# A change to a kernel

A Trainium2 kernel in raw Bass. Each change is traced through the code before it is run; then its result is given, and at the end why.

## The inputs

The reference program's inputs, by name, type and shape:

~~~text
x: float32 [6250, 64]
src: int32 [206250]
dst: int32 [206250]
edge_attr_32: float32 [206250, 32]
L0_gnn_W1: float32 [160, 64]
L0_gnn_b1: float32 [64]
L0_gnn_W2: float32 [64, 64]
L0_gnn_b2: float32 [64]
L0_gnn_Wa1: float32 [160, 64]
L0_gnn_ba1: float32 [64]
L0_gnn_Wa2: float32 [64, 1]
L0_gnn_ba2: float32 [1]
L0_gnn_Wu1: float32 [128, 64]
L0_gnn_bu1: float32 [64]
L0_gnn_Wu2: float32 [64, 64]
L0_gnn_bu2: float32 [64]
~~~

## The kernel

This version passes the check below. Parts that the changes do not touch are left out, as marked.

~~~python
import concourse.bass as bass
from concourse import mybir
from contextlib import ExitStack
N_EDGES = 206250
EDGE_TILES = 20
F32 = mybir.dt.float32
I32 = mybir.dt.int32
ALU = mybir.AluOpType
ACT = mybir.ActivationFunctionType
AX = mybir.AxisListType
def build(nc, x, src, dst, dst_row, efT, W1, b1, W2, b2, Wa1, ba1, Wa2, ba2, Wu1, bu1, Wu2, bu2, out):
    N, D = x.shape
    DE, C = efT.shape
    U = W2.shape[0]
    E = N_EDGES
    P = 128
    H2 = 2 * U
    U1 = U + 1
    TG = EDGE_TILES
    GE = TG * P
    NG = -(-C // GE)
    LAST = NG - 1
    TQ = 4
    NQ = TG // TQ
    TL = (C - LAST * GE) // P
    DUP = C - E
    WIN = P - DE
    NT = -(-N // P)
    NP = NT * P
    LT = N - (NT - 1) * P
    NBT = 4
    NB = NT // NBT
    NPAIR = (NT + 1) // 2
    UT = 8
    UB = NT // UT
    RING = 6
    ACT_ODD = 6
# ... lines 38 to 40 left out
    PIECES = [(0, 4 * NBT), (4 * NBT, 8 * NBT), (8 * NBT, NT)]
    EPS = 1e-5
    LOW = -3.0e38
    p_tab = nc.dram_tensor("p_tab", (N, H2), F32).ap()
    q_tab = nc.dram_tensor("q_tab", (N, H2), F32).ap()
    ctx = ExitStack()
    with ctx:
        def sb(name, shape, dt=F32):
            return ctx.enter_context(nc.sbuf_tensor(name, shape, dt))
        def sem(name):
            return ctx.enter_context(nc.semaphore(name))
        def flat(t):
            return t[:].rearrange("p a b -> p (a b)")
        ident = sb("ident", [P, P])
        iota = sb("iota", [P, P])
        row_no = sb("row_no", [P, 1])
        ones = sb("ones", [P, P])
# ... lines 58 to 63 left out
        ba2c = sb("ba2c", [P, 1])
# ... lines 65 to 80 left out
        bad = sb("bad", [P, 3])
# ... lines 82 to 87 left out
        bad1 = sb("bad1", [1, 4])
        flag = sb("flag", [1, 1], I32)
        src_all = sb("src_all", [P, C // P], I32)
        src_i = sb("src_i", [P, TG], I32)
        dst_g = sb("dst_g", [P, TG], I32)
        dst_b = sb("dst_b", [WIN, TG * P], I32)
        rel = sb("rel", [P, C // P])
        rel_g = sb("rel_g", [P, 2, TG])
        q_win = sb("q_win", [P, 2, H2])
        p_rows = sb("p_rows", [P, 2, TG * H2])
        hot = sb("hot", [P, TG * WIN])
        comb = sb("comb", [P, 2, TG * P])
        s2 = sb("s2", [P, 2, TG, 2 * U1])
        prod = sb("prod", [P, 3 * TQ, U])
        lg = sb("lg", [P, TG])
        lgb = sb("lgb", [P, TG])
        pmax = sb("pmax", [P, 1])
        gmax = sb("gmax", [1, 1])
        neg_max = sb("neg_max", [P, NG])
        fade = sb("fade", [P, 2])
        v = sb("v", [P, TG, U1])
        acc = sb("acc", [U1, NP])
        ref = sb("ref", [U1, NP])
        zall = sb("zall", [P, 1])
        rz = sb("rz", [P, 1])
        s2_all = s2[:].rearrange("p a t u -> p (a t u)")
        dst_i = s2_all[:, 0:C // P].bitcast(I32)
        rows = s2_all[:, C // P:C // P + RING * NBT * H2].rearrange("p (a t u) -> p a t u", a=RING, t=NBT)
# ... lines 116 to 120 left out
        bank = [ctx.enter_context(nc.psum_tensor(f"bank{i}", [P, 512], F32)) for i in range(8)]
        ps_z = bank[0:NQ]
        ps_small = bank[5]
        ps_part = bank[6]
# ... lines 125 to 137 left out
            sem(n) for n in ("xc_ok", "sq_ok", "std_ok", "ww_done", "ww_ok", "scale_ok"))
        x_ld = [sem(f"x_ld{h}") for h in range(len(PIECES))]
        (base_ok, baseB_done, baseB_ok, var_ok, hn_ok, hT_done, h_ok, p_done, p_act, p_dve, q_done, q_ok) = (
            sem(n) for n in ("base_ok", "baseB_done", "baseB_ok", "var_ok", "hn_ok", "hT_done", "h_ok",
                             "p_done", "p_act", "p_dve", "q_done", "q_ok"))
        row_st = [sem(f"row_st{i}") for i in range(RING)]
        ef_ld = [sem("ef_ld0"), sem("ef_ld1")]
        src_ld = [sem("src_ld0"), sem("src_ld1")]
        dst_ld, dst_b_ld = sem("dst_ld"), sem("dst_b_ld")
        win_ld = [sem("win_ld0"), sem("win_ld1")]
        gath = [[sem(f"gath{a}{q}") for q in range(NQ)] for a in range(2)]
        (row_ok, rel_ok, hot_ok, abs_ok, comb_ok) = (sem(n) for n in ("row_ok", "rel_ok", "hot_ok", "abs_ok", "comb_ok"))
        (z_done, z_ok, silu_ok, s_ok, lg_ok, pmax_ok, maxT_done, gmax_ok, maxB_done, negm_ok) = (
            sem(n) for n in ("z_done", "z_ok", "silu_ok", "s_ok", "lg_ok", "pmax_ok", "maxT_done",
                             "gmax_ok", "maxB_done", "negm_ok"))
        (w_ok, wm_ok, v_ok, part_done, acc_ok, ref_ok) = (
            sem(n) for n in ("w_ok", "wm_ok", "v_ok", "part_done", "acc_ok", "ref_ok"))
        (bad_ok, misfit_ok, flag_ok) = (sem(n) for n in ("bad_ok", "misfit_ok", "flag_ok"))
        (ws_ok, zp_ok, refx_ok, scaled_ok, zall_done, zall_ok, rz_ok) = (
            sem(n) for n in ("ws_ok", "zp_ok", "refx_ok", "scaled_ok", "zall_done", "zall_ok", "rz_ok"))
        (u_done, su_ok, y_done, y_ok) = (
            sem(n) for n in ("u_done", "su_ok", "y_done", "y_ok"))
        out_st = [sem("out_st0"), sem("out_st1")]
        (g_start, g_ld, g_gath, g_z, g_zok, g_th, g_pmax, g_maxT, g_gmax, g_maxB, g_negm, g_w, g_v, g_hot, g_part,
         g_acc, g_step) = (
            sem("g_" + n) for n in ("start", "ld", "gath", "z", "zok", "th", "pmax", "maxT", "gmax", "maxB", "negm",
                                    "w", "v", "hot", "part", "acc", "step"))
        turn = sem("turn")
        g_acc0, g_dve, g_silu, g_rel = sem("g_acc0"), sem("g_dve"), sem("g_silu"), sem("g_rel")
        g_zp, g_zall, g_zsum, g_rz, g_scale = (sem("g_" + n) for n in ("zp", "zall", "zsum", "rz", "scale"))
        def wait(eng, s, n):
            if not (isinstance(n, int) and n <= 0):
                eng.wait_ge(s, n)
        def groups(eng, body):
            for g in range(NG):
                body(g, g % 2)
        def tiles_of(b):
            return NBT if b < NB else 1
        def units(b):
            return UT if b < UB else 1
        def rows_of(b):
            return P if b < UB else U
        def by_act(b):
            return 2 * max(0, min(b + 1, ACT_ODD)) + max(0, b + 1 - ACT_ODD)
        def by_dve(b):
            return max(0, min(b + 1, NB) - ACT_ODD)
        def written_before(i):
            return 16 * (i // RING)
        def rows_stored(eng, fills):
            for k in range(RING):
                eng.wait_ge(row_st[k], 16 * len(range(k, fills, RING)))
        def is_last(g):
            return isinstance(g, int) and g == LAST
        def following(g):
            return tuple(g + k if not isinstance(g, int) or g + k <= LAST else None for k in (1, 2))
        def tiles(g):
            return TL if is_last(g) else TG
        def per(a, g, n):
            return (g - a) * (n // 2) + n
        def halves(t):
            return t.rearrange("p (t h u) -> p t h u", t=TQ, h=2)
        def silu_rows(a, q):
            return s2[:, a, q * TQ:(q + 1) * TQ, :].rearrange("p t (h u) -> p t h u", h=2)[:, :, :, 0:U]
        def load_window(eng, g, a):
            node = eng.value_load(base_i[0:1, bass.ds(g, 1)], min_val=0, max_val=N - WIN)
            eng.dma_start(q_win[0:WIN, a, :], q_tab[bass.ds(node, WIN), :]).then_inc(win_ld[a], 16)
        def load_ef(eng, g, a, s):
            T = tiles(g)
            eng.dma_start(comb[WIN:P, a, 0:T * P], efT[:, bass.ds(g * GE, T * P)]).then_inc(s, 16)
        def load_dst_b(eng, g):
            T = tiles(g)
            eng.dma_start(dst_b[:, 0:T * P], dst_row[:, bass.ds(g * GE, T * P)].broadcast_to([WIN, T * P])).then_inc(dst_b_ld, 16)
        x_t = x[0:(NT - 1) * P, :].rearrange("(t p) d -> p t d", p=P)
        p_t = p_tab[0:(NT - 1) * P, :].rearrange("(t p) d -> p t d", p=P)
        q_t = q_tab[0:(NT - 1) * P, :].rearrange("(t p) d -> p t d", p=P)
        out_t = out[0:(NT - 1) * P, :].rearrange("(t p) d -> p t d", p=P)
        WS = 16 * (2 * 2 + 4 + 2 + 3 + 1 + 4)
# ... lines 215 to 248 left out
            def store_rows(tab, tab_t, b, i):
                if b < NB:
                    sp.dma_start(tab_t[:, b * NBT:(b + 1) * NBT, :], rows[:, i % RING, :, :]).then_inc(row_st[i % RING], 16)
                else:
                    sp.dma_start(tab[(NT - 1) * P:N, :], rows[0:LT, i % RING, 0, :]).then_inc(row_st[i % RING], 16)
# ... lines 254 to 269 left out
            def load_group(g, a):
                nxt2 = following(g)[1]
                if nxt2 is not None:
                    sp.wait_ge(abs_ok, 2 * g + 4)
                    load_dst_b(sp, nxt2)
                    sp.wait_ge(z_done, (g + 1) * NQ)
                    load_ef(sp, nxt2, a, ef_ld[a])
                    load_window(sp, nxt2, a)
# ... lines 278 to 287 left out
        def _(pool):
# ... lines 289 to 304 left out
            def gather(g, a):
                if g < 2:
                    pool.wait_ge(src_ld[g], 16)
                for q in range(tiles(g) // TQ):
                    if not (isinstance(g, int) and g < 2):
                        pool.wait_ge(z_ok, (g - 2) * NQ + q + 1)
                    for t in range(q * TQ, (q + 1) * TQ):
                        pool.indirect_dma_start(p_rows[:, a, t * H2:(t + 1) * H2], None, p_tab,
                                                bass.IndirectOffsetOnAxis(src_all[:, g * TG + t:g * TG + t + 1], 0)).then_inc(gath[a][q], 16)
# ... lines 314 to 316 left out
            with pool.If(misfit == 1):
                nc.gpsimd.iota(tile0[:], [[P, NT]], base=0, channel_multiplier=0,
                               allow_small_or_imprecise_dtypes=True).then_inc(g_step, 1)
                def gather_all(g):
                    pool.wait_ge(g_start, g + 1)
                    pool.dma_start(dst_g[:, 0:tiles(g)], dst[:, bass.ds(g * TG, tiles(g))]).then_inc(g_ld, 16)
                    pool.dma_start(src_i[:, 0:tiles(g)], src[:, bass.ds(g * TG, tiles(g))]).then_inc(g_ld, 16)
                    load_ef(pool, g, 0, g_ld)
                    pool.wait_ge(g_ld, (g + 1) * 48)
                    pool.sem_inc(turn, 1)
                    for t in range(tiles(g)):
                        pool.indirect_dma_start(p_rows[:, 0, t * H2:(t + 1) * H2], None, p_tab,
                                                bass.IndirectOffsetOnAxis(src_i[:, t:t + 1], 0)).then_inc(g_gath, 16)
                        pool.indirect_dma_start(p_rows[:, 1, t * H2:(t + 1) * H2], None, q_tab,
                                                bass.IndirectOffsetOnAxis(dst_g[:, t:t + 1], 0)).then_inc(g_gath, 16)
                gather_all(0)
                with pool.Fori(1, LAST) as g:
# ... lines 334 to 336 left out
        def _(act):
            t0, t1 = PIECES[1]
            act.dma_start(x_sb[:, t0:t1, :], x_t[:, t0:t1, :]).then_inc(x_ld[1], 16)
            for j in range(2):
                half = slice(j * D, (j + 1) * D)
                act.dma_start(w_p[half, 0:U], W1[0:D, :]).then_inc(w_ld, 16)
                act.dma_start(w_p[half, U:H2], Wa1[0:D, :]).then_inc(w_ld, 16)
                act.dma_start(w_q[half, 0:U], W1[D:2 * D, :]).then_inc(w_ld, 16)
                act.dma_start(w_q[half, U:H2], Wa1[D:2 * D, :]).then_inc(w_ld, 16)
            act.wait_ge(const_ok, 1)
            nc.scalar.activation(rz[:], ones[:, 0:1], ACT.Sqrt)
            def square(h):
                ts = slice(*PIECES[h])
                act.wait_ge(xc_ok, h + 1)
                nc.scalar.activation(sq[:, ts, :], xc[:, ts, :], ACT.Square).then_inc(sq_ok, 1)
            def root(count, t0, t1):
                act.wait_ge(var_ok, count)
                nc.scalar.activation(stat[:, 3, t0:t1], stat[:, 0, t0:t1], ACT.Sqrt).then_inc(std_ok, 1)
            def node_rows(b):
                act.wait_ge(hT_done, b + 1)
                n = (tiles_of(b) + 1) // 2 * P
                nc.scalar.activation(hP[:, 2 * b * P:2 * b * P + n], ps_hT[b % 2][:, 0:n], ACT.Relu).then_inc(h_ok, 1)
            def take_p(b):
                act.wait_ge(p_done, b + 1)
                wait(act, row_st[b % RING], written_before(b))
                for j in range(min(2 if b < ACT_ODD else 1, tiles_of(b))):
                    n = (tiles_of(b) + 1) // 2
                    nc.scalar.activation(rows[:, b % RING, j:tiles_of(b):2, :], ps_p[b % 2][j][:, 0:n * H2].rearrange("p (k u) -> p k u", u=H2),
                                         ACT.Copy).then_inc(p_act, 1)
# ... lines 366 to 377 left out
            HALF = [(0, 2 * TQ * P), (2 * TQ * P, TG * P)]
            def one_hot_abs(g, a, k):
                c0, c1 = HALF[k][0], min(HALF[k][1], tiles(g) * P)
                if k == 0:
                    act.wait_ge(dst_b_ld, 16 * (g + 1))
                    wait(act, z_done, (g - 1) * NQ)
                nc.scalar.activation(comb[0:WIN, a, c0:c1], dst_b[:, c0:c1], ACT.Abs, bias=row_of[0:WIN, bass.ds(g, 1)]).then_inc(abs_ok, 1)
            def one_hot_relu(g, a, k):
                c0, c1 = HALF[k][0], min(HALF[k][1], tiles(g) * P)
                act.wait_ge(abs_ok, 2 * g + k + 1)
                nc.scalar.activation(comb[0:WIN, a, c0:c1], comb[0:WIN, a, c0:c1], ACT.Relu, scale=-1.0, bias=ones[0:WIN, 0:1]).then_inc(comb_ok, 1)
            act.wait_ge(row_ok, 1)
            for g in range(2):
                for k in range(2):
                    one_hot_abs(g, g, k)
                    one_hot_relu(g, g, k)
            nc.scalar.activation(ref[:], ones[0:U1, 0:1].broadcast_to([U1, NP]), ACT.Copy, scale=LOW).then_inc(low_ok, 1)
            def weights(g, a):
                act.wait_ge(negm_ok, g + 1)
                nm = neg_max[:, bass.ds(g, 1)]
                act.sem_inc(turn, 1)
                nc.scalar.activation(ps_w[:, 0:tiles(g)], lgb[:, 0:tiles(g)], ACT.Exp, bias=nm).then_inc(w_ok, 1)
                if not (isinstance(g, int) and g == 0):
                    nc.scalar.activation(fade[:, a:a + 1], neg_max[:, bass.ds(g - 1, 1)], ACT.Exp, scale=-1.0, bias=nm).then_inc(w_ok, 1)
                else:
                    nc.scalar.activation(fade[:, a:a + 1], row_no[:], ACT.Exp).then_inc(w_ok, 1)
            def group(g, a):
                nxt2 = following(g)[1]
                if is_last(g):
                    weights(g - 1, 1 - a)
                for q in range(tiles(g) // TQ):
                    act.wait_ge(z_ok, g * NQ + q + 1)
                    nc.scalar.activation(silu_rows(a, q), halves(ps_z[q][:]), ACT.Silu).then_inc(silu_ok, 1)
                    if q == 2:
                        if g > 0 and not is_last(g):
                            weights(g - 1, 1 - a)
                        if nxt2 is not None:
                            one_hot_abs(nxt2, a, 0)
                    if q == 3 and nxt2 is not None:
                        one_hot_relu(nxt2, a, 0)
                    if q == 4 and nxt2 is not None:
                        one_hot_abs(nxt2, a, 1)
                        one_hot_relu(nxt2, a, 1)
            groups(act, group)
            weights(LAST, 0)
            act.wait_ge(ref_ok, 2 * LAST + 1)
            act.wait_ge(low_ok, 3)
            for b in range(UB + 1):
                c = slice(b * UT * P, (b * UT + units(b)) * P)
                nc.scalar.activation(ref[:, c], ref[:, c], ACT.Exp, bias=last_neg[0:U1, :]).then_inc(refx_ok, 1)
            act.wait_ge(flag_ok, 1)
            misfit = act.value_load(flag[0:1, 0:1], min_val=0, max_val=1)
            with act.If(misfit == 1):
                def group_any(g):
                    for q in range(tiles(g) // TQ):
                        act.wait_ge(g_zok, g * NQ + q + 1)
                        nc.scalar.activation(silu_rows(0, q), halves(ps_z[q % 2][:]), ACT.Silu).then_inc(g_th, 1)
                    act.wait_ge(g_negm, g + 1)
                    nc.scalar.activation(ps_w[:, 0:tiles(g)], lgb[:, 0:tiles(g)], ACT.Exp, bias=neg_max[:, 1:2]).then_inc(g_w, 1)
                    nc.scalar.activation(fade[:, 0:1], neg_max[:, 0:1], ACT.Exp, scale=-1.0, bias=neg_max[:, 1:2]).then_inc(g_w, 1)
                group_any(0)
                with act.Fori(1, LAST) as g:
                    group_any(g)
                group_any(LAST)
            for b in range(UB + 1):
                n = (units(b) + 1) // 2 * P
                act.wait_ge(u_done, b + 1)
                wait(act, y_done, b - 1)
                nc.scalar.activation(su[0:rows_of(b), b % 2, 0:n], ps_u[b % 5][0:rows_of(b), 0:n], ACT.Silu, bias=bu1c[0:rows_of(b), :]).then_inc(su_ok, 1)
        @block.tensor
        def _(pe):
            pe.wait_ge(ident_ok, 1)
            pe.wait_ge(w_ld, 128)
            def transpose_rows(b):
                pe.wait_ge(hn_ok, min(b // NBT, 2) + 1)
                wait(pe, h_ok, b - 1)
                for k in range((tiles_of(b) + 1) // 2):
                    pair = xc[:, 4 * b + 2 * k:4 * b + 2 * k + 2, :].rearrange("p t d -> p (t d)")
                    last = nc.tensor.transpose(ps_hT[b % 2][:, k * P:(k + 1) * P], pair, ident[:])
                last.then_inc(hT_done, 1)
            def table_rows(b, w, done):
                for t in range(tiles_of(b)):
                    k, half = t // 2, slice(t % 2 * D, (t % 2 + 1) * D)
                    last = nc.tensor.matmul(ps_p[b % 2][t % 2][:, k * H2:(k + 1) * H2], hP[half, (2 * b + k) * P:(2 * b + k + 1) * P], w[half, :],
                                            start=True, stop=True)
                last.then_inc(done, 1)
            transpose_rows(0)
            for b in range(NB + 1):
                if b < NB:
                    transpose_rows(b + 1)
                pe.wait_ge(h_ok, b + 1)
                wait(pe, p_act, by_act(b - 2))
                wait(pe, p_dve, by_dve(b - 2))
                table_rows(b, w_p, p_done)
                if b == 9:
                    pe.wait_ge(base_ok, 1)
                    nc.tensor.matmul(ps_small[:, 0:NG], ones[0:1, :], base_f[:], start=True, stop=True).then_inc(baseB_done, 1)
            for b in range(NB + 1):
                if b == 0:
                    pe.wait_ge(p_act, by_act(NB))
                    pe.wait_ge(p_dve, by_dve(NB))
                wait(pe, q_ok, b - 1)
                table_rows(b, w_q, q_done)
            pe.wait_ge(w_ld2, WS)
            pe.wait_ge(baseB_ok, 1)
            nc.tensor.transpose(ps_ww[0:U, 0:U1], w2e[:], ident[0:U1, 0:U1]).then_inc(ww_done, 1)
            pe.wait_ge(ww_ok, 1)
            nc.tensor.matmul(ps_ww[0:U1, 0:U], w2T[:], wu1a[:], start=True, stop=True).then_inc(ww_done, 1)
            pe.wait_ge(ww_ok, 2)
            pe.wait_ge(q_ok, NB + 1)
            def zmm(g, a, q):
                if q == 0:
                    pe.wait_ge(ef_ld[a], per(a, g, 16))
                    pe.wait_ge(win_ld[a], per(a, g, 16))
                wait(pe, silu_ok, (g - 1) * NQ + q + 1)
                if q in (0, 2):
                    pe.wait_ge(comb_ok, 2 * g + 1 + q // 2)
                for t in range(q * TQ, (q + 1) * TQ):
                    last = nc.tensor.matmul(ps_z[q][:, (t % TQ) * H2:(t % TQ + 1) * H2], comb[:, a, t * P:(t + 1) * P], q_win[:, a, :],
                                            start=True, stop=True)
                last.then_inc(z_done, 1)
            def sums(g):
                pe.wait_ge(v_ok, g + 1)
                pe.wait_ge(hot_ok, 2 * g + 2)
                wait(pe, acc_ok, g)
                T = tiles(g)
                for t in range(T):
                    last = nc.tensor.matmul(ps_part[0:U1, 0:WIN], v[:, t, :], hot[:, t * WIN:(t + 1) * WIN], start=(t == 0), stop=(t == T - 1))
                last.then_inc(part_done, 1)
            def column_max(g):
                pe.wait_ge(pmax_ok, g + 1)
                if g == 1:
                    pe.wait_ge(bad_ok, 1)
                    nc.tensor.transpose(ps_small[0:1, P:2 * P], bad[:, 2:3], ident[:])
                nc.tensor.transpose(ps_small[0:1, 0:P], pmax[:], ident[:]).then_inc(maxT_done, 1)
            def spread_max(g):
                pe.wait_ge(gmax_ok, g + 1)
                nc.tensor.matmul(ps_small[:, 0:1], ones[0:1, :], gmax[:], start=True, stop=True).then_inc(maxB_done, 1)
            def group(g, a):
                nxt = following(g)[0]
                late = not (isinstance(g, int) and g == 0)
                quarters = range(tiles(nxt) // TQ) if nxt is not None else []
                if late:
                    column_max(g - 1)
                for q in [q for q in (0,) if q in quarters]:
                    zmm(nxt, 1 - a, q)
                if late:
                    spread_max(g - 1)
                for q in [q for q in (1, 2, 3, 4) if q in quarters]:
                    zmm(nxt, 1 - a, q)
                if late:
                    sums(g - 1)
            def own_part(b):
                n = (units(b) + 1) // 2 * P
                wait(pe, su_ok, b - 4)
                nc.tensor.matmul(ps_u[b % 5][0:rows_of(b), 0:n], wu1d[:, 0:rows_of(b)], hP[:, b * UT // 2 * P:b * UT // 2 * P + n], start=True, stop=False)
            for q in range(NQ):
                zmm(0, 0, q)
            groups(pe, group)
            pe.wait_ge(silu_ok, (LAST - 1) * NQ + 5)
            own_part(0)
            own_part(1)
            column_max(LAST)
            spread_max(LAST)
            pe.wait_ge(zp_ok, 1)
            pe.wait_ge(silu_ok, LAST * NQ + TL // TQ)
            nc.tensor.matmul(ps_zall, ones[:], zp[:], start=True, stop=True).then_inc(zall_done, 1)
            sums(LAST)
            pe.wait_ge(flag_ok, 1)
            misfit = pe.value_load(flag[0:1, 0:1], min_val=0, max_val=1)
            with pe.If(misfit == 1):
                def group_any(g):
                    pe.wait_ge(g_ld, (g + 1) * 48)
                    T = tiles(g)
                    for q in range(T // TQ):
                        wait(pe, g_zok, g * NQ + q - 1)
                        pe.sem_inc(turn, 1)
                        for t in range(q * TQ, (q + 1) * TQ):
# ... lines 556 to 558 left out
                    pe.wait_ge(g_pmax, g + 1)
                    nc.tensor.transpose(ps_small[0:1, 0:P], pmax[:], ident[:]).then_inc(g_maxT, 1)
                    pe.wait_ge(g_gmax, g + 1)
                    nc.tensor.matmul(ps_small[:, 0:1], ones[0:1, :], gmax[:], start=True, stop=True).then_inc(g_maxB, 1)
                    pe.wait_ge(g_v, g + 1)
                    def tile_sums(i):
                        pe.wait_ge(g_hot, i + 1)
                        for t in range(T):
                            last = nc.tensor.matmul(ps_part[0:U1, 0:P], v[:, t, :], hot_g[:, t, :], start=(t == 0), stop=(t == T - 1))
                        last.then_inc(g_part, 1)
# ... lines 569 to 575 left out
                pe.wait_ge(g_zp, 1)
                nc.tensor.matmul(ps_zall, ones[:], zp[:], start=True, stop=True).then_inc(g_zall, 1)
                pe.wait_ge(g_scale, 1)
            pe.wait_ge(scale_ok, 1)
            def aggregate(b):
                n = (units(b) + 1) // 2
                pe.wait_ge(scaled_ok, b + 1)
                for j in range(min(2, units(b))):
                    cols = acc[:, b * UT * P:(b * UT + units(b)) * P].rearrange("p (t n) -> p t n", n=P)[:, j::2, :]
                    last = nc.tensor.matmul(ps_u[b % 5][j * U:(j + 1) * U, 0:n * P].rearrange("p (t n) -> p t n", n=P), wws[:], cols,
                                            start=False, stop=True)
                last.then_inc(u_done, 1)
            def new_rows(b):
                pe.wait_ge(su_ok, b + 1)
                wait(pe, y_ok, b - 1)
                for k in range((units(b) + 1) // 2):
                    n = D * min(2, units(b) - 2 * k)
                    last = nc.tensor.matmul(ps_y[b % 2][:, k * P:k * P + n], su[0:n, b % 2, k * P:(k + 1) * P], wu2d[0:n, 0:n], start=True, stop=True)
                last.then_inc(y_done, 1)
# ... lines 595 to 603 left out
        def _(dve):
            steps = [0]
            def chain(ins):
                steps[0] += 1
                ins.then_inc(dve_step, 1)
                dve.wait_ge(dve_step, steps[0])
            var, std, inv, t1, t2, scale = (stat[:, i, :] for i in (0, 3, 4, 1, 2, 5))
            def centre(h):
                ts, big = slice(*PIECES[h]), [P, PIECES[h][1] - PIECES[h][0], D]
                dve.wait_ge(x_ld[h], 32 if h == 2 else 16)
                chain(nc.vector.tensor_reduce(stat[:, 0, ts], x_sb[:, ts, :], AX.X, ALU.add))
                chain(nc.vector.tensor_scalar(stat[:, 1, ts], stat[:, 0, ts], 1.0 / D, None, ALU.mult))
                nc.vector.tensor_tensor(xc[:, ts, :], x_sb[:, ts, :], stat[:, 1, ts].unsqueeze(2).broadcast_to(big), ALU.subtract).then_inc(xc_ok, 1)
            def variance(h):
                ts = slice(*PIECES[h])
                dve.wait_ge(sq_ok, h + 1)
                chain(nc.vector.tensor_reduce(stat[:, 2, ts], sq[:, ts, :], AX.X, ALU.add))
                nc.vector.tensor_scalar(var[:, ts], stat[:, 2, ts], 1.0 / D, EPS, ALU.mult, ALU.add).then_inc(var_ok, 1)
            def inverse_root(count, a, b):
                ts = slice(a, b)
                dve.wait_ge(std_ok, count)
                chain(nc.vector.reciprocal(inv[:, ts], std[:, ts]))
                chain(nc.vector.tensor_tensor(t1[:, ts], var[:, ts], inv[:, ts], ALU.mult))
                chain(nc.vector.tensor_tensor(t2[:, ts], t1[:, ts], inv[:, ts], ALU.mult))
                chain(nc.vector.tensor_scalar(t1[:, ts], t2[:, ts], -0.5, 1.5, ALU.mult, ALU.add))
                chain(nc.vector.tensor_tensor(scale[:, ts], inv[:, ts], t1[:, ts], ALU.mult))
            def normalise(h):
                ts, big = slice(*PIECES[h]), [P, PIECES[h][1] - PIECES[h][0], D]
                nc.vector.tensor_tensor(xc[:, ts, :], xc[:, ts, :], scale[:, ts].unsqueeze(2).broadcast_to(big), ALU.mult).then_inc(hn_ok, 1)
            def take_p(b):
                dve.wait_ge(p_done, b + 1)
                wait(dve, row_st[b % RING], written_before(b))
                nc.vector.tensor_copy(rows[:, b % RING, 1::2, :], ps_p[b % 2][1][:, 0:2 * H2].rearrange("p (k u) -> p k u", u=H2)).then_inc(p_dve, 1)
            def take_q(b):
                i = NB + 1 + b
                dve.wait_ge(q_done, b + 1)
                wait(dve, row_st[i % RING], written_before(i))
                for j in range(min(2, tiles_of(b))):
                    n = (tiles_of(b) + 1) // 2
                    last = nc.vector.tensor_tensor(rows[:, i % RING, j:tiles_of(b):2, :], ps_p[b % 2][j][:, 0:n * H2].rearrange("p (k u) -> p k u", u=H2),
                                                   b_q[:].unsqueeze(1).broadcast_to([P, n, H2]), ALU.add)
                last.then_inc(q_ok, 1)
# ... lines 646 to 663 left out
            dve.wait_ge(const_ok, 4)
            nc.vector.tensor_scalar(row_of[:], ps_small[:, 0:NG], -1.0, row_no[:], ALU.mult, ALU.add).then_inc(row_ok, 1)
            nc.vector.tensor_copy(base[:], ps_small[:, 0:NG]).then_inc(baseB_ok, 1)
            dve.wait_ge(w_ld2, WS)
            for b in range(NB + 1):
# ... lines 669 to 671 left out
            CG = LAST * TG
            nc.vector.tensor_tensor(rel[:, 0:CG].rearrange("p (g t) -> p g t", t=TG), dst_i[:, 0:CG].rearrange("p (g t) -> p g t", t=TG),
                                    base[:, 0:LAST].unsqueeze(2).broadcast_to([P, LAST, TG]), ALU.subtract).then_inc(rel_ok, 1)
            nc.vector.tensor_scalar(rel[:, CG:CG + TL], dst_i[:, CG:CG + TL], base[:, LAST:NG], None, ALU.subtract).then_inc(rel_ok, 1)
            dve.wait_ge(ww_done, 1)
            nc.vector.tensor_copy(w2T[:], ps_ww[0:U, 0:U1]).then_inc(ww_ok, 1)
# ... lines 678 to 685 left out
            def worst_fit():
                dve.wait_ge(rel_ok, 2)
                chain(nc.vector.tensor_tensor(back[:, 0:LAST], base_f[:, 0:LAST], base_f[:, 1:NG], ALU.subtract))
                chain(nc.vector.tensor_reduce(bad1[:, 0:1], back[:, 0:LAST], AX.X, ALU.max))
                chain(nc.vector.tensor_reduce(bad[:, 0:1], rel[:], AX.X, ALU.max))
                chain(nc.vector.tensor_reduce(bad[:, 1:2], rel[:], AX.X, ALU.min))
                chain(nc.vector.tensor_scalar(bad[:, 0:1], bad[:, 0:1], float(1 - WIN), None, ALU.add))
                nc.vector.scalar_tensor_tensor(bad[:, 2:3], bad[:, 1:2], -1.0, bad[:, 0:1], ALU.mult, ALU.max).then_inc(bad_ok, 1)
            def set_flag():
                dve.wait_ge(misfit_ok, 1)
                chain(nc.vector.tensor_tensor(bad1[:, 2:3], bad1[:, 1:2], bad1[:, 0:1], ALU.max))
                nc.vector.tensor_scalar(flag[:], bad1[:, 2:3], 0.0, None, ALU.is_gt).then_inc(flag_ok, 1)
            def one_hots(g, k):
                T = tiles(g)
                t0, n = k * (T // 2), T // 2
                nc.vector.tensor_tensor(hot[:, t0 * WIN:(t0 + n) * WIN].rearrange("p (t n) -> p t n", t=n),
                                        iota_c[:, 0:WIN].unsqueeze(1).broadcast_to([P, n, WIN]),
                                        rel[:, bass.ds(g * TG + t0, n)].unsqueeze(2).broadcast_to([P, n, WIN]), ALU.is_equal).then_inc(hot_ok, 1)
            def set_ref(g, node):
                nc.vector.tensor_scalar(ref[:, bass.ds(node, WIN)], ones[0:U1, 0:WIN], neg_max[0:U1, bass.ds(g, 1)], -1.0, ALU.mult, ALU.mult).then_inc(ref_ok, 1)
            def add_part(g, a):
                node = dve.value_load(base_i[0:1, bass.ds(g, 1)], min_val=0, max_val=N - WIN)
                dve.wait_ge(part_done, g + 1)
                win = acc[:, bass.ds(node, WIN)]
                nc.vector.scalar_tensor_tensor(win, win, fade[0:U1, a:a + 1], ps_part[0:U1, 0:WIN], ALU.mult, ALU.add).then_inc(acc_ok, 1)
                set_ref(g, node)
                nc.vector.scalar_tensor_tensor(zp[:], zp[:], fade[:, a:a + 1], wsum[:, a:a + 1], ALU.mult, ALU.add).then_inc(ref_ok, 1)
            def logits(a, q0, q1, silu_sem, silu_count, s_sem, base_count):
                t0, t1 = q0 * TQ, q1 * TQ
                att = s2[:, a, t0:t1, U1:U1 + U]
                dve.wait_ge(silu_sem, silu_count)
                wait(dve, s_sem, base_count)
                nc.vector.tensor_tensor(prod[:, 0:t1 - t0], att, wa2c.unsqueeze(1).broadcast_to([P, t1 - t0, U]), ALU.mult).then_inc(s_sem, 1)
                dve.wait_ge(s_sem, base_count + 1)
                nc.vector.tensor_reduce(lg[:, t0:t1], prod[:, 0:t1 - t0], AX.X, ALU.add).then_inc(s_sem, 1)
            def weigh(T, a, ab):
                nc.vector.tensor_reduce(wsum[:, a:a + 1], ps_w[:, 0:T], AX.X, ALU.add)
                return nc.vector.tensor_tensor(v[:, 0:T, :], s2[:, ab, 0:T, 0:U1], ps_w[:, 0:T].unsqueeze(2).broadcast_to([P, T, U1]), ALU.mult)
            def add_rows(g, a, q):
                dve.wait_ge(z_done, g * NQ + q + 1)
                dve.wait_ge(gath[a][q], per(a, g, 16 * TQ))
                nc.vector.tensor_tensor(ps_z[q][:], ps_z[q][:], p_rows[:, a, q * 512:(q + 1) * 512], ALU.add).then_inc(z_ok, 1)
            def group_max(g):
                dve.wait_ge(maxT_done, g + 1)
                if g == 1:
                    nc.vector.tensor_reduce(bad1[:, 1:2], ps_small[0:1, P:2 * P], AX.X, ALU.max).then_inc(misfit_ok, 1)
                nc.vector.tensor_reduce(gmax[:], ps_small[0:1, 0:P], AX.X, ALU.max).then_inc(gmax_ok, 1)
                if g == 1:
                    set_flag()
            def running_max(g):
                dve.wait_ge(maxB_done, g + 1)
                nm = neg_max[:, bass.ds(g, 1)]
                if isinstance(g, int) and g == 0:
                    nc.vector.tensor_scalar(nm, ps_small[:, 0:1], -1.0, None, ALU.mult).then_inc(negm_ok, 1)
                else:
                    nc.vector.scalar_tensor_tensor(nm, ps_small[:, 0:1], -1.0, neg_max[:, bass.ds(g - 1, 1)], ALU.mult, ALU.min).then_inc(negm_ok, 1)
            def weighted(g, a):
                T = tiles(g)
                dve.wait_ge(w_ok, 2 * g + 2)
                weigh(T, a, a).then_inc(v_ok, 1)
            def group(g, a):
                nxt = following(g)[0]
                late = not (isinstance(g, int) and g == 0)
                T = tiles(g)
                for q in range(T // TQ):
                    if q + 1 < T // TQ:
                        add_rows(g, a, q + 1)
                    if q == 2 and late:
                        one_hots(g - 1, 1)
                    if q == 1:
                        logits(a, 0, 2, silu_ok, g * NQ + 2, s_ok, g * 4)
                    if q == T // TQ - 1:
                        logits(a, 2, T // TQ, silu_ok, g * NQ + T // TQ, s_ok, g * 4 + 2)
                    if q == 0 and late:
                        group_max(g - 1)
                    if q == 1 and late:
                        running_max(g - 1)
                        if g > 1:
                            add_part(g - 2, a)
                        one_hots(g - 1, 0)
                    if q == 2 and late:
                        weighted(g - 1, 1 - a)
                dve.wait_ge(s_ok, (g + 1) * 4)
                nc.vector.tensor_scalar(lgb[:, 0:T], lg[:, 0:T], ba2c[:], None, ALU.add).then_inc(lg_ok, 1)
                dve.wait_ge(lg_ok, g + 1)
                nc.vector.tensor_reduce(pmax[:], lgb[:, 0:T], AX.X, ALU.max).then_inc(pmax_ok, 1)
                if nxt is not None:
                    add_rows(nxt, 1 - a, 0)
            def last_group(g, a):
                Q = TL // TQ
                group_max(g - 1)
                running_max(g - 1)
                add_part(g - 2, a)
                one_hots(g - 1, 0)
                one_hots(g - 1, 1)
                weighted(g - 1, 1 - a)
                for q in range(Q):
                    if q > 0:
                        add_rows(g, a, q)
                    logits(a, q, q + 1, silu_ok, g * NQ + q + 1, s_ok, g * 4 + q * 2)
                    if q == Q - 2:
                        add_part(g - 1, 1 - a)
                        one_hots(g, 0)
                        one_hots(g, 1)
                dve.wait_ge(s_ok, g * 4 + Q * 2)
                nc.vector.tensor_scalar(lgb[:, 0:TL], lg[:, 0:TL], ba2c[:], None, ALU.add).then_inc(lg_ok, 1)
                dve.wait_ge(lg_ok, g + 1)
                nc.vector.tensor_reduce(pmax[:], lgb[:, 0:TL], AX.X, ALU.max).then_inc(pmax_ok, 1)
            def total_weight(zall_done, zall_ok, rz_ok, scale_ok):
                dve.wait_ge(zall_done, 1)
                nc.vector.tensor_copy(zall[:], ps_zall).then_inc(zall_ok, 1)
                dve.wait_ge(zall_ok, 1)
                nc.vector.reciprocal(rz[:], zall[:]).then_inc(rz_ok, 1)
                dve.wait_ge(rz_ok, 1)
                nc.vector.tensor_scalar(wws[:], ww[:], rz[0:U1, :], None, ALU.mult).then_inc(scale_ok, 1)
            add_rows(0, 0, 0)
            for g in range(LAST):
                group(g, g % 2)
                if g == 0:
                    worst_fit()
                if g == 2:
                    nc.vector.tensor_tensor(x_sb[:], x_sb[:], bu2c.unsqueeze(1).broadcast_to([P, NT, D]), ALU.add).then_inc(x_ok, 1)
            last_group(LAST, 0)
            node = dve.value_load(base_i[0:1, LAST:NG], min_val=0, max_val=N - WIN)
            group_max(LAST)
            running_max(LAST)
            dve.wait_ge(negm_ok, NG)
            set_ref(LAST, node)
            nc.vector.tensor_copy(last_neg[:], neg_max[:, LAST:NG]).then_inc(low_ok, 1)
            dve.wait_ge(w_ok, 2 * NG)
            nc.vector.tensor_tensor(ps_w[:, 0:TL], ps_w[:, 0:TL], mask[:], ALU.mult).then_inc(wm_ok, 1)
            dve.wait_ge(wm_ok, 1)
            nc.vector.tensor_reduce(wsum[:, 0:1], ps_w[:, 0:TL], AX.X, ALU.add).then_inc(ws_ok, 1)
            dve.wait_ge(ws_ok, 1)
            nc.vector.scalar_tensor_tensor(zp[:], zp[:], fade[:, 0:1], wsum[:, 0:1], ALU.mult, ALU.add).then_inc(zp_ok, 1)
            nc.vector.tensor_tensor(v[:, 0:TL, :], s2[:, 0, 0:TL, 0:U1], ps_w[:, 0:TL].unsqueeze(2).broadcast_to([P, TL, U1]), ALU.mult).then_inc(v_ok, 1)
            total_weight(zall_done, zall_ok, rz_ok, scale_ok)
            dve.wait_ge(part_done, NG)
            win = acc[:, bass.ds(node, WIN)]
            nc.vector.scalar_tensor_tensor(win, win, fade[0:U1, 0:1], ps_part[0:U1, 0:WIN], ALU.mult, ALU.add).then_inc(acc_ok, 1)
            dve.wait_ge(acc_ok, NG)
            misfit = dve.value_load(flag[0:1, 0:1], min_val=0, max_val=1)
            with dve.If(misfit == 1):
                nc.vector.memset(acc[:], 0.0).then_inc(g_acc0, 1)
                nc.vector.memset(neg_max[:, 0:1], -LOW).then_inc(g_acc0, 1)
                nc.vector.memset(zp[:], 0.0).then_inc(g_acc0, 1)
                dve.wait_ge(g_acc0, 3)
                dve.wait_ge(g_step, 1)
                def group_any(g):
                    nc.vector.memset(bad[:, 0:1], 0.0).then_inc(g_start, 1)
                    k = [0]
                    per_group = NQ + 6
                    T = tiles(g)
                    def link(ins):
                        k[0] += 1
                        ins.then_inc(g_dve, 1)
                        dve.wait_ge(g_dve, g * per_group + k[0])
                    dve.wait_ge(g_gath, g * 32 * TG + 32 * T)
                    for q in range(T // TQ):
                        dve.wait_ge(g_z, g * NQ + q + 1)
                        link(nc.vector.tensor_tensor(ps_z[q % 2][:], ps_z[q % 2][:], p_rows[:, 0, q * 512:(q + 1) * 512], ALU.add))
                        nc.vector.tensor_tensor(ps_z[q % 2][:], ps_z[q % 2][:], p_rows[:, 1, q * 512:(q + 1) * 512], ALU.add).then_inc(g_zok, 1)
                        logits(0, q, q + 1, g_th, g * NQ + q + 1, g_silu, (g * NQ + q) * 2)
                    dve.wait_ge(g_silu, (g * NQ + T // TQ) * 2)
                    link(nc.vector.tensor_scalar(lgb[:, 0:T], lg[:, 0:T], ba2c[:], None, ALU.add))
                    nc.vector.tensor_reduce(pmax[:], lgb[:, 0:T], AX.X, ALU.max).then_inc(g_pmax, 1)
                    dve.wait_ge(g_maxT, g + 1)
                    nc.vector.tensor_reduce(gmax[:], ps_small[0:1, 0:P], AX.X, ALU.max).then_inc(g_gmax, 1)
                    dve.wait_ge(g_maxB, g + 1)
                    nc.vector.scalar_tensor_tensor(neg_max[:, 1:2], ps_small[:, 0:1], -1.0, neg_max[:, 0:1], ALU.mult, ALU.min).then_inc(g_negm, 1)
                    dve.wait_ge(g_w, 2 * g + 2)
                    link(nc.vector.tensor_copy(neg_max[:, 0:1], neg_max[:, 1:2]))
# ... lines 858 to 867 left out
                    def tile_sums(i, count):
                        nc.vector.tensor_scalar(rel_g[:, 1, 0:T], rel_g[:, 0, 0:T], tile0[:, bass.ds(i, 1)], None, ALU.subtract).then_inc(g_rel, 1)
                        dve.wait_ge(g_rel, count + 1)
                        nc.vector.tensor_tensor(hot_g[:, 0:T, :], iota_c.unsqueeze(1).broadcast_to([P, T, P]),
                                                rel_g[:, 1, 0:T].unsqueeze(2).broadcast_to([P, T, P]), ALU.is_equal).then_inc(g_hot, 1)
                        dve.wait_ge(g_part, count + 1)
                        cols = acc[:, bass.ds(i * P, P)]
                        nc.vector.tensor_tensor(cols, cols, ps_part[0:U1, 0:P], ALU.add).then_inc(g_acc, 1)
                        dve.wait_ge(g_acc, count + 1)
                    dve.sem_inc(turn, 1)
# ... lines 878 to 888 left out
            def rescale(b):
                c = slice(b * UT * P, (b * UT + units(b)) * P)
                dve.wait_ge(refx_ok, b + 1)
                nc.vector.tensor_tensor(acc[:, c], acc[:, c], ref[:, c], ALU.mult).then_inc(scaled_ok, 1)
            def whole_y(b):
                n = units(b)
                dve.wait_ge(y_done, b + 1)
                wait(dve, out_st[b % 2], 8 * (b - b % 2))
                nc.vector.tensor_tensor(y[:, b % 2, 0:n, :], ps_y[b % 2][:, 0:n * D].rearrange("p (t d) -> p t d", t=n),
                                        x_sb[:, b * UT:b * UT + n, :], ALU.add).then_inc(y_ok, 1)
# ... lines 899 to 905 left out
_INS = ["x"] + ["L0_gnn_" + n for n in ("W1", "b1", "W2", "b2", "Wa1", "ba1", "Wa2", "ba2", "Wu1", "bu1", "Wu2", "bu2")]
def kernel(**inputs):
# ... lines 908 to 910 left out
    P = 128
    GE = EDGE_TILES * P
# ... lines 913 to 926 left out
    for name in ["x", "src", "dst", "dst_row", "efT"] + _INS[1:]:
        a = np.ascontiguousarray(laid[name])
        arrays[name] = a
        args.append(nc.dram_tensor(name, a.shape, mybir.dt.from_np(a.dtype), kind="ExternalInput").ap())
    args.append(nc.dram_tensor("out", inputs["x"].shape, F32, kind="ExternalOutput").ap())
# ... lines 932 to 935 left out
~~~

## The check

Each version is built for the chip and then run in the instruction-level simulator with its race detector on. The run must end, and the outputs must be finite and agree with the reference within bounds. A version can fail by a data race, a semaphore race, a deadlock, NaN or inf, wrong values, a read of memory that it has not written, or a refusal by the build. The simulator fills memory that was never written with NaN and refuses most reads of bytes that still belong to an earlier tile. The race detector takes semaphore waits and drains, with what follows from them, as order. Queue order serves between TensorE's matmuls and transposes, except in the row-tile case below; on another engine it does not order a compute instruction's write after an earlier compute instruction's read, whatever the distance. It also counts as data races, when nothing orders them, two engines on one PSUM bank and 32-partition quadrant, reads included; two matmuls from different row tiles of one tiling mode into one bank and quadrant; and two Pool instructions in which different Q7 cores both read or both write the same 16 partitions, the cores being counted from each operand's start partition. A wait on an engine's compute instruction covers its earlier compute instructions. Most reads of SBUF or PSUM bytes last written under another tensor's name are refused, padding included.

## Change 1, to the kernel above

~~~diff
--- before.py
+++ after.py
@@ -100,7 +100,10 @@
         s2 = sb("s2", [P, 2, TG, 2 * U1])
         prod = sb("prod", [P, 3 * TQ, U])
         lg = sb("lg", [P, TG])
-        lgb = sb("lgb", [P, TG])
+        lgb = sb("lgb", [P, 4 * TG])
+        qmax = sb("qmax", [32, 1])
+        qmaxB = sb("qmaxB", [32, 32])
+        top = sb("top", [32, 1])
         pmax = sb("pmax", [P, 1])
         gmax = sb("gmax", [1, 1])
         neg_max = sb("neg_max", [P, NG])
@@ -147,9 +150,8 @@
         win_ld = [sem("win_ld0"), sem("win_ld1")]
         gath = [[sem(f"gath{a}{q}") for q in range(NQ)] for a in range(2)]
         (row_ok, rel_ok, hot_ok, abs_ok, comb_ok) = (sem(n) for n in ("row_ok", "rel_ok", "hot_ok", "abs_ok", "comb_ok"))
-        (z_done, z_ok, silu_ok, s_ok, lg_ok, pmax_ok, maxT_done, gmax_ok, maxB_done, negm_ok) = (
-            sem(n) for n in ("z_done", "z_ok", "silu_ok", "s_ok", "lg_ok", "pmax_ok", "maxT_done",
-                             "gmax_ok", "maxB_done", "negm_ok"))
+        (z_done, z_ok, silu_ok, s_ok, lg_ok, qmax_ok, qmaxB_ok, top_ok, negm_ok) = (
+            sem(n) for n in ("z_done", "z_ok", "silu_ok", "s_ok", "lg_ok", "qmax_ok", "qmaxB_ok", "top_ok", "negm_ok"))
         (w_ok, wm_ok, v_ok, part_done, acc_ok, ref_ok) = (
             sem(n) for n in ("w_ok", "wm_ok", "v_ok", "part_done", "acc_ok", "ref_ok"))
         (bad_ok, misfit_ok, flag_ok) = (sem(n) for n in ("bad_ok", "misfit_ok", "flag_ok"))
@@ -393,7 +395,7 @@
                     one_hot_relu(g, g, k)
             nc.scalar.activation(ref[:], ones[0:U1, 0:1].broadcast_to([U1, NP]), ACT.Copy, scale=LOW).then_inc(low_ok, 1)
             def weights(g, a):
-                act.wait_ge(negm_ok, g + 1)
+                act.wait_ge(negm_ok, 4 * (g + 1))
                 nm = neg_max[:, bass.ds(g, 1)]
                 act.sem_inc(turn, 1)
                 nc.scalar.activation(ps_w[:, 0:tiles(g)], lgb[:, 0:tiles(g)], ACT.Exp, bias=nm).then_inc(w_ok, 1)
@@ -501,28 +503,18 @@
                 pe.wait_ge(hot_ok, 2 * g + 2)
                 wait(pe, acc_ok, g)
                 T = tiles(g)
+                if g == 1:
+                    pe.wait_ge(bad_ok, 1)
+                    nc.tensor.transpose(ps_part[0:1, P:2 * P], bad[:, 2:3], ident[:])
                 for t in range(T):
                     last = nc.tensor.matmul(ps_part[0:U1, 0:WIN], v[:, t, :], hot[:, t * WIN:(t + 1) * WIN], start=(t == 0), stop=(t == T - 1))
                 last.then_inc(part_done, 1)
-            def column_max(g):
-                pe.wait_ge(pmax_ok, g + 1)
-                if g == 1:
-                    pe.wait_ge(bad_ok, 1)
-                    nc.tensor.transpose(ps_small[0:1, P:2 * P], bad[:, 2:3], ident[:])
-                nc.tensor.transpose(ps_small[0:1, 0:P], pmax[:], ident[:]).then_inc(maxT_done, 1)
-            def spread_max(g):
-                pe.wait_ge(gmax_ok, g + 1)
-                nc.tensor.matmul(ps_small[:, 0:1], ones[0:1, :], gmax[:], start=True, stop=True).then_inc(maxB_done, 1)
             def group(g, a):
                 nxt = following(g)[0]
                 late = not (isinstance(g, int) and g == 0)
                 quarters = range(tiles(nxt) // TQ) if nxt is not None else []
-                if late:
-                    column_max(g - 1)
                 for q in [q for q in (0,) if q in quarters]:
                     zmm(nxt, 1 - a, q)
-                if late:
-                    spread_max(g - 1)
                 for q in [q for q in (1, 2, 3, 4) if q in quarters]:
                     zmm(nxt, 1 - a, q)
                 if late:
@@ -537,8 +529,6 @@
             pe.wait_ge(silu_ok, (LAST - 1) * NQ + 5)
             own_part(0)
             own_part(1)
-            column_max(LAST)
-            spread_max(LAST)
             pe.wait_ge(zp_ok, 1)
             pe.wait_ge(silu_ok, LAST * NQ + TL // TQ)
             nc.tensor.matmul(ps_zall, ones[:], zp[:], start=True, stop=True).then_inc(zall_done, 1)
@@ -706,6 +696,9 @@
             def add_part(g, a):
                 node = dve.value_load(base_i[0:1, bass.ds(g, 1)], min_val=0, max_val=N - WIN)
                 dve.wait_ge(part_done, g + 1)
+                if g == 1:
+                    nc.vector.tensor_reduce(bad1[:, 1:2], ps_part[0:1, P:2 * P], AX.X, ALU.max).then_inc(misfit_ok, 1)
+                    set_flag()
                 win = acc[:, bass.ds(node, WIN)]
                 nc.vector.scalar_tensor_tensor(win, win, fade[0:U1, a:a + 1], ps_part[0:U1, 0:WIN], ALU.mult, ALU.add).then_inc(acc_ok, 1)
                 set_ref(g, node)
@@ -725,55 +718,60 @@
                 dve.wait_ge(z_done, g * NQ + q + 1)
                 dve.wait_ge(gath[a][q], per(a, g, 16 * TQ))
                 nc.vector.tensor_tensor(ps_z[q][:], ps_z[q][:], p_rows[:, a, q * 512:(q + 1) * 512], ALU.add).then_inc(z_ok, 1)
-            def group_max(g):
-                dve.wait_ge(maxT_done, g + 1)
-                if g == 1:
-                    nc.vector.tensor_reduce(bad1[:, 1:2], ps_small[0:1, P:2 * P], AX.X, ALU.max).then_inc(misfit_ok, 1)
-                nc.vector.tensor_reduce(gmax[:], ps_small[0:1, 0:P], AX.X, ALU.max).then_inc(gmax_ok, 1)
-                if g == 1:
-                    set_flag()
+            def biased(g):
+                T = tiles(g)
+                dve.wait_ge(s_ok, (g + 1) * 4 if g < LAST else g * 4 + T // TQ * 2)
+                nc.vector.tensor_scalar(lgb[:, 0:T], lg[:, 0:T], ba2c[:], None, ALU.add).then_inc(lg_ok, 1)
+                for k in range(1, 4):
+                    lanes = slice(32 * k, 32 * (k + 1))
+                    nc.vector.tensor_scalar(lgb[0:32, k * T:(k + 1) * T], lg[lanes, 0:T], ba2c[lanes, :], None, ALU.add).then_inc(lg_ok, 1)
+            def lane_max(g):
+                T = tiles(g)
+                dve.wait_ge(lg_ok, 4 * (g + 1))
+                nc.vector.tensor_reduce(qmax[:], lgb[0:32, 0:4 * T], AX.X, ALU.max).then_inc(qmax_ok, 1)
+            def spread_max(g):
+                dve.wait_ge(qmax_ok, g + 1)
+                nc.vector.transpose(qmaxB[:], qmax[:].broadcast_to([32, 32])).then_inc(qmaxB_ok, 1)
+                dve.wait_ge(qmaxB_ok, g + 1)
+                nc.vector.tensor_reduce(top[:], qmaxB[:], AX.X, ALU.max).then_inc(top_ok, 1)
             def running_max(g):
-                dve.wait_ge(maxB_done, g + 1)
-                nm = neg_max[:, bass.ds(g, 1)]
-                if isinstance(g, int) and g == 0:
-                    nc.vector.tensor_scalar(nm, ps_small[:, 0:1], -1.0, None, ALU.mult).then_inc(negm_ok, 1)
-                else:
-                    nc.vector.scalar_tensor_tensor(nm, ps_small[:, 0:1], -1.0, neg_max[:, bass.ds(g - 1, 1)], ALU.mult, ALU.min).then_inc(negm_ok, 1)
+                dve.wait_ge(top_ok, g + 1)
+                wait(dve, negm_ok, 4 * g)
+                for k in range(4):
+                    nm = neg_max[32 * k:32 * (k + 1), bass.ds(g, 1)]
+                    if g == 0:
+                        nc.vector.tensor_scalar(nm, top[:], -1.0, None, ALU.mult).then_inc(negm_ok, 1)
+                    else:
+                        nc.vector.scalar_tensor_tensor(nm, top[:], -1.0, neg_max[0:32, bass.ds(g - 1, 1)], ALU.mult, ALU.min).then_inc(negm_ok, 1)
             def weighted(g, a):
                 T = tiles(g)
                 dve.wait_ge(w_ok, 2 * g + 2)
                 weigh(T, a, a).then_inc(v_ok, 1)
             def group(g, a):
-                nxt = following(g)[0]
-                late = not (isinstance(g, int) and g == 0)
-                T = tiles(g)
-                for q in range(T // TQ):
-                    if q + 1 < T // TQ:
-                        add_rows(g, a, q + 1)
-                    if q == 2 and late:
-                        one_hots(g - 1, 1)
-                    if q == 1:
-                        logits(a, 0, 2, silu_ok, g * NQ + 2, s_ok, g * 4)
-                    if q == T // TQ - 1:
-                        logits(a, 2, T // TQ, silu_ok, g * NQ + T // TQ, s_ok, g * 4 + 2)
-                    if q == 0 and late:
-                        group_max(g - 1)
-                    if q == 1 and late:
-                        running_max(g - 1)
-                        if g > 1:
-                            add_part(g - 2, a)
-                        one_hots(g - 1, 0)
-                    if q == 2 and late:
-                        weighted(g - 1, 1 - a)
-                dve.wait_ge(s_ok, (g + 1) * 4)
-                nc.vector.tensor_scalar(lgb[:, 0:T], lg[:, 0:T], ba2c[:], None, ALU.add).then_inc(lg_ok, 1)
-                dve.wait_ge(lg_ok, g + 1)
-                nc.vector.tensor_reduce(pmax[:], lgb[:, 0:T], AX.X, ALU.max).then_inc(pmax_ok, 1)
-                if nxt is not None:
-                    add_rows(nxt, 1 - a, 0)
+                nxt = g + 1
+                late = g > 0
+                add_rows(g, a, 1)
+                if late:
+                    spread_max(g - 1)
+                add_rows(g, a, 2)
+                if late:
+                    running_max(g - 1)
+                logits(a, 0, 2, silu_ok, g * NQ + 2, s_ok, g * 4)
+                add_rows(g, a, 3)
+                add_rows(g, a, 4)
+                if g > 1:
+                    add_part(g - 2, a)
+                if late:
+                    one_hots(g - 1, 0)
+                    one_hots(g - 1, 1)
+                    weighted(g - 1, 1 - a)
+                logits(a, 2, NQ, silu_ok, g * NQ + NQ, s_ok, g * 4 + 2)
+                biased(g)
+                add_rows(nxt, 1 - a, 0)
+                lane_max(g)
             def last_group(g, a):
                 Q = TL // TQ
-                group_max(g - 1)
+                spread_max(g - 1)
                 running_max(g - 1)
                 add_part(g - 2, a)
                 one_hots(g - 1, 0)
@@ -787,10 +785,8 @@
                         add_part(g - 1, 1 - a)
                         one_hots(g, 0)
                         one_hots(g, 1)
-                dve.wait_ge(s_ok, g * 4 + Q * 2)
-                nc.vector.tensor_scalar(lgb[:, 0:TL], lg[:, 0:TL], ba2c[:], None, ALU.add).then_inc(lg_ok, 1)
-                dve.wait_ge(lg_ok, g + 1)
-                nc.vector.tensor_reduce(pmax[:], lgb[:, 0:TL], AX.X, ALU.max).then_inc(pmax_ok, 1)
+                biased(g)
+                lane_max(g)
             def total_weight(zall_done, zall_ok, rz_ok, scale_ok):
                 dve.wait_ge(zall_done, 1)
                 nc.vector.tensor_copy(zall[:], ps_zall).then_inc(zall_ok, 1)
@@ -807,9 +803,9 @@
                     nc.vector.tensor_tensor(x_sb[:], x_sb[:], bu2c.unsqueeze(1).broadcast_to([P, NT, D]), ALU.add).then_inc(x_ok, 1)
             last_group(LAST, 0)
             node = dve.value_load(base_i[0:1, LAST:NG], min_val=0, max_val=N - WIN)
-            group_max(LAST)
+            spread_max(LAST)
             running_max(LAST)
-            dve.wait_ge(negm_ok, NG)
+            dve.wait_ge(negm_ok, 4 * NG)
             set_ref(LAST, node)
             nc.vector.tensor_copy(last_neg[:], neg_max[:, LAST:NG]).then_inc(low_ok, 1)
             dve.wait_ge(w_ok, 2 * NG)
~~~

### Trace

1. Hunks in order.
 - Buffers: `lgb` grows to `[P, 4 * TG]`; new SBUF `qmax` [32,1], `qmaxB` [32,32], `top` [32,1].
 - Semaphores: `pmax_ok, maxT_done, gmax_ok, maxB_done` go; `qmax_ok, qmaxB_ok, top_ok` come.
 - ACT `weights`: the wait becomes `negm_ok >= 4 * (g + 1)`.
 - PE: `column_max` and `spread_max` go (bank 5); the transpose of `bad` moves into `sums(1)`, to bank 6 columns 128:256.
 - DVE `add_part`: at g == 1 it reduces that row and calls `set_flag`.
 - DVE: `group_max` is replaced by `biased`, `lane_max`, `spread_max` and a four-part `running_max`; `group` is reordered.
 - `last_group` and the tail call the new functions, with `negm_ok` at `4 * NG`.

2. Sizes. E = 206250 needs 1612 tiles of 128 (it must divide by TQ). That gives NG = 81, LAST = 80, TL = 12, so Q = 3. The printed `last_group(LAST, 0)` agrees with an even LAST. From `q * 512` and TQ = 4, H2 = 128, U = 64, U1 = 65. The padding that forms C is in `kernel`, partly left out. Growth is 240 + 4 + 128 + 4 bytes per partition before padding; the total cannot be formed.

3. Is the maximum complete? `biased` writes `lgb[:, 0:T]` on all partitions, then for k = 1..3 `lgb[0:32, k*T:(k+1)*T]` from `lg[lanes, 0:T]`. At T = 20 the pieces are 20:40, 40:60, 60:80; at T = 12 they are 12:24, 24:36, 36:48. `lane_max` reads `lgb[0:32, 0:4 * T]`, all written in the same group, so no stale column enters. The pieces do not overlap the first write. Scalar pointer `ba2c[lanes, :]` and input start in the same quadrant; only the output starts elsewhere. The Trainium skill's hang rule concerns two SBUF tensor inputs in different quadrants, which these do not have.

4. Transpose: `qmax[:].broadcast_to([32, 32])` gives in[j, i] = qmax[j], so `qmaxB[i, j] = qmax[j]`, and the reduction leaves the maximum on all 32 partitions of `top`. The block is 32×32, SBUF to SBUF, within what the Trainium skill's VectorE page allows. Of a zero step in the input or fp32 here, the skill says nothing against or for; element steps are ordinary access pattern fields. This stays a small build risk.

5. `running_max`: k = 0..3 write partitions 0:32, 32:64, 64:96, 96:128 of column g. Inputs are `top[:]` and `neg_max[0:32, g-1]`, both starting at partition 0. The read of column g-1 is covered by `wait(dve, negm_ok, 4 * g)`: g = 1 waits 4, g = 40 waits 160, g = 80 waits 320, each what earlier groups give. ACT waits 4, 164, 324 for the same groups. The tail waits `4 * NG` = 324.

6. DVE reads and later writes, which queue order does not order.
 - `lg`: read by four instructions of `biased(g)`, rewritten by `logits` of g+1. `lane_max(g)` waits `lg_ok >= 4 * (g + 1)` between them.
 - `lgb`: `lane_max(g-1)` reads it; `spread_max(g-1)` waits `qmax_ok >= g` before `biased(g)`. ACT's Exp of g-1 reads it too; `weighted(g-1)` waits `w_ok >= 2 * g` first.
 - `qmax`: read by the transpose, then `qmaxB_ok >= g + 1` is waited on before the next `lane_max`.
 - `qmaxB`: its reader is covered by `top_ok` in `running_max`.
 - `top`: can `spread_max(g+1)` overwrite it while the last part of `running_max(g)` reads? Its own `negm_ok` wait comes later. But `weighted(g)` lies between and waits `w_ok`, which ACT gives only after `negm_ok >= 4 * (g + 1)`. That holds for g = 0 (group 1) and g = 79 (`last_group`).

7. ACT sides. `weights(g)` writes `ps_w` after `negm_ok` of g, issued after `weighted(g-1)` read it. `fade[a]`, rewritten by `weights(g, a)`, was read by `add_part(g-2, a)` in DVE group g, before `running_max(g)` in group g+1. Silu of group g overwrites `s2[:, a]` once `z_ok` reaches g*5 + 1, from `add_rows(nxt, 1 - a, 0)` at the end of DVE group g-1, after `weighted(g-2)` there. `set_ref` reads `neg_max[0:65, g-2]`, ordered by `w_ok` of an earlier group.

8. Reordered `group`. `add_rows` goes 1, 2, 3, 4, then next 0, so `z_ok` keeps its meaning for ACT and the gathers. `add_part(g-2)` waits `part_done >= g-1` before `one_hots(g-1)` and `weighted(g-1)` overwrite `hot` and `v`; at g = 1 there is no earlier reader. `logits(a, 2, NQ)` uses 12 columns of `prod`, its full size, with base g*4 + 2.
 `wsum[a]` is written by `weighted(g, a)` in group g+1 after the `zp` read in group g: `add_part(g-1)` waits on `sums(g-1)`, which waits `v_ok` issued after that read.

9. Removed PE waits. The `pmax_ok` and `gmax_ok` waits throttled PE. `zmm` retains `silu_ok` for the bank, `comb_ok`, `ef_ld` and `win_ld`; the silu itself follows DVE's add through `z_ok`. `sums` retains `v_ok`, `hot_ok`, `acc_ok`. At the end, `zp_ok` is later on DVE than either removed increment, so the zall matmul loses no order. The bank of `ps_zall` is in omitted lines.

10. `bad` on bank 6. In `sums(1)` the transpose comes after `wait(pe, acc_ok, 1)`, so DVE's read of the bank in `add_part(0)` is over. It writes columns 128:256; the sums write 0:WIN, at most 128. Could `start=(t == 0)` destroy the row? The Trainium skill says only bits are cleared and the bytes stay. Both operations contract over 128 partitions, so no second row tile arises.
 `add_part(1)` waits `part_done >= 2`, reduces the row, and its `acc_ok` increment comes later; `sums(2)` waits `acc_ok >= 2`, covering the reduction.

11. `set_flag` now runs in DVE group 3. `bad1[:, 0:1]` was chained in `worst_fit`, and `misfit_ok` covers column 1. `chain` counts in emission order, so its later waits match. Pool, ACT and PE wait `flag_ok` before they read `flag`; DVE's own read comes after `dve.wait_ge(acc_ok, NG)`.

12. Deadlock? Group 1: DVE adds quarters 1 and 2 before `running_max(0)`; ACT needs z_ok 8 for its third Silu, then waits `negm_ok >= 4`, which DVE issues without needing ACT. Then `logits(a, 0, 2)` needs Silu 7, already ahead. `weighted(0)` needs ACT's Exp, free of later DVE work. Group 40: `add_part(38)` needs `sums(38)` in PE group 39, behind `zmm(40, 4)`, which needs Silu 200 of group 39, already due. `add_rows(41, ·, 0)` needs `zmm(41, 0)` and Silu 201. In `sums(1)`, `bad_ok` comes after DVE group 0. No cycle.

13. Last group. ACT first waits `negm_ok >= 320`, met by `running_max(79)`. `add_part(79)` waits `part_done` 80 from `sums(79)`, whose `v_ok` 80 was issued. `biased(80)` waits `320 + 6`, matching three `logits`. `spread_max(80)` precedes the final `running_max`.

14. The misfit branch still uses its own `pmax`, `gmax` and g_ semaphores; `group_any` is partly left out. Printed writes come first there.

15. Weighing: no printed access lacks order and no count disagrees. The riskiest new access is the overwrite of `top`, closed by `dve.wait_ge(w_ok, 2 * g + 2)` in `weighted`; next the row kept in bank 6. The remaining doubt is the broadcast transpose at build and the unseen lines. The forecast is a pass.

Verdict before the run: it passes the check (chance of passing: 83 in 100).

### Result

The version passed the check.

## Why change 1 passed

A near version failed with a data race:

~~~text
PsumBankConflict: PSUM bank conflict (core 0): Activation WRITE(bank5) and the earlier PE WRITE(bank5) both use PSUM bank 5, partitions 0-31, and nothing orders them: the earlier instruction is PE instruction #211 and engine Activation is only synchronized with PE instructions through #178.
Prior Instruction I-9516 :  PE Matmult wait:S[bad_ok]>=1 out=[dt.float32@bank5_set+128:[[512, 1], [1, 128]]] in=[dt.float32@ident_set:[[128, 128], [1, 128]], dt.float32@bad_set+2:[[3, 128], [1, 1]]] start_tensor_calc=True stop_tensor_calc=True is_transpose=True tile_size=(128, 32) tile_position=(0, 0)  update:S[badT_done]++1
[cut]
~~~

From that version to this one (the hunks that bear on the fault; 2 others are left out):

~~~diff
--- before.py
+++ after.py
@@ -504,10 +504,10 @@
                 wait(pe, acc_ok, g)
                 T = tiles(g)
+                if g == 1:
+                    pe.wait_ge(bad_ok, 1)
+                    nc.tensor.transpose(ps_part[0:1, P:2 * P], bad[:, 2:3], ident[:])
                 for t in range(T):
                     last = nc.tensor.matmul(ps_part[0:U1, 0:WIN], v[:, t, :], hot[:, t * WIN:(t + 1) * WIN], start=(t == 0), stop=(t == T - 1))
                 last.then_inc(part_done, 1)
-            def turn_bad():
-                pe.wait_ge(bad_ok, 1)
-                nc.tensor.transpose(ps_small[0:1, P:2 * P], bad[:, 2:3], ident[:]).then_inc(badT_done, 1)
             def group(g, a):
                 nxt = following(g)[0]
@@ -516,6 +516,4 @@
                 for q in [q for q in (0,) if q in quarters]:
                     zmm(nxt, 1 - a, q)
-                if g == 2:
-                    turn_bad()
                 for q in [q for q in (1, 2, 3, 4) if q in quarters]:
                     zmm(nxt, 1 - a, q)
@@ -699,4 +697,7 @@
                 node = dve.value_load(base_i[0:1, bass.ds(g, 1)], min_val=0, max_val=N - WIN)
                 dve.wait_ge(part_done, g + 1)
+                if g == 1:
+                    nc.vector.tensor_reduce(bad1[:, 1:2], ps_part[0:1, P:2 * P], AX.X, ALU.max).then_inc(misfit_ok, 1)
+                    set_flag()
                 win = acc[:, bass.ds(node, WIN)]
                 nc.vector.scalar_tensor_tensor(win, win, fade[0:U1, a:a + 1], ps_part[0:U1, 0:WIN], ALU.mult, ALU.add).then_inc(acc_ok, 1)
@@ -743,8 +744,4 @@
                     else:
                         nc.vector.scalar_tensor_tensor(nm, top[:], -1.0, neg_max[0:32, bass.ds(g - 1, 1)], ALU.mult, ALU.min).then_inc(negm_ok, 1)
-            def misfit_max():
-                dve.wait_ge(badT_done, 1)
-                nc.vector.tensor_reduce(bad1[:, 1:2], ps_small[0:1, P:2 * P], AX.X, ALU.max).then_inc(misfit_ok, 1)
-                set_flag()
             def weighted(g, a):
                 T = tiles(g)
~~~

The easiest break was the transpose of `bad`, once `column_max` and `spread_max` left the loop. It must share a bank only with users that PE is ordered against.

The near version kept it in bank 5: `ps_small[0:1, P:2 * P]`, issued by `turn_bad()` at g == 2. The message gives PE's transpose I-9516 (`badT_done`) as PE #211 and an Activation write to bank 5, with Activation synchronized only through PE #178. That write is likely the Exp into `ps_w` in `weights(1)`; the definition of `ps_w` is left out. `weights` waits only for `negm_ok`, and `running_max` no longer waits for a PE result in bank 5. Before the change, `negm_ok` followed `maxB_done`, so ACT came after PE's bank 5 work.

The rule, from the check, the message and the Trainium skill's PSUM page: two engines on one bank and quadrant need an order, even at disjoint columns.

This version writes `ps_part[0:1, P:2 * P]` in bank 6. `wait(pe, acc_ok, g)` puts it after `add_part(0)`; `dve.wait_ge(part_done, g + 1)` puts the reduction after PE; the later `acc_ok` increment holds back `sums(2)`.

On a chip. No chip run of this version is shown, and a pass in the simulator leaves that open.

The trace in hindsight. The forecast was right. Step 10 decided it: `acc_ok` and `part_done` order the moved row in bank 6. Steps 7 and 9 did not ask which PE work still shared a bank with ACT's `ps_w`, the conflict that the near version shows.

Step 5 is false in one number: "ACT waits 4, 164, 324 for the same groups". The groups named are 1, 40 and 80; `4 * (g + 1)` gives 8, 164 and 324, and 4 belongs to g = 0. Nothing later rests on it.

The pass settles, for build and simulator, the broadcast transpose of step 4 and the deadlock question of step 12. The bank of `ps_zall` (step 9) and `group_any` (step 14) rested on left-out lines.

To carry over. When a change takes TensorE out of a chain that another engine's waits followed, check each PSUM bank where TensorE still writes for an engine that was ordered only through that chain. Prefer a bank whose existing waits already order every user both ways.
